# A change to a kernel

A Trainium2 kernel in raw Bass. Each change is traced through the code before it is run; then its result is given, and at the end why.

## The kernel

This version passes the check below. Parts that the changes do not touch are left out, as marked.

~~~python
import math
from contextlib import ExitStack
import numpy as np
import concourse.bass as bass
from concourse import mybir
F32 = mybir.dt.float32
F32R = mybir.dt.float32r
BF16 = mybir.dt.bfloat16
ALU = mybir.AluOpType
ACT = mybir.ActivationFunctionType
X = mybir.AxisListType.X
P = 128
EPS = 1e-5
BANK = 512
ds = bass.ds
def stepper(engine, semaphore, base=0):
# ... lines 17 to 24 left out
    engine.nop(nofuse=True)
def sbuf(nc, ctx, name, shape, dt=F32):
    return ctx.enter_context(nc.sbuf_tensor(name, shape, dt))
class Core:
    def __init__(self, nc, ctx, dram):
        self.nc, self.ctx, self.dram = nc, ctx, dram
        self.B, self.T, self.C = dram["x"].shape
        self.tiles = self.B * self.T // P
# ... lines 33 to 40 left out
        self.ps = ctx.enter_context(nc.psum_tensor("ps", [P, 8, BANK], F32))
# ... lines 42 to 44 left out
def semaphore(core, name):
    return core.ctx.enter_context(core.nc.semaphore(name))
class Norm:
    def __init__(self, core, ctx, name, n, groups=1):
        self.core, self.n = core, n
# ... lines 50 to 56 left out
def norm_moments(norm, dve, rows, use, group=0):
# ... lines 58 to 64 left out
def norm_rstd(norm, pool, use, group=0):
# ... lines 66 to 69 left out
    pool.tensor_tensor(norm.rstd[:, columns], norm.rstd[:, columns], norm.core.minus_half[:, 0:norm.n],
                       ALU.pow).then_inc(norm.inverse, 1)
# ... lines 72 to 80 left out
HEAD = 8
GROUP = 4
PARTS = 3
SCORE_PRODUCTS = ((0, 0), (1, 0), (2, 0), (0, 1), (1, 1), (0, 2))
STACK_HALF = 64
class Stacks:
    RING = 3
    LOADS = 2 * (PARTS + len(SCORE_PRODUCTS))
    def __init__(self, core, ctx, q_parts_dram, k_parts_dram, router):
        sb = lambda name, shape, dt=F32: sbuf(core.nc, ctx, name, shape, dt)
        self.k = sb("k_stacks", [P, self.RING, 2, core.T], BF16)
        self.q = sb("q_stacks", [P, self.RING, 2, core.T], BF16)
        self.v1 = sb("v_and_one", [P, self.RING, core.per_batch, GROUP, 32])
        pairs = GROUP * core.per_batch
        self.mx_half, self.mx = sb("maxima_of_halves", [P, 2, 2, 2, pairs // 2, 1]), sb("maxima", [P, pairs])
        self.neg_rest, self.neg_parts = sb("neg_max_rest", [pairs, P]), sb("neg_max_parts", [pairs, PARTS, P], BF16)
# ... lines 97 to 102 left out
        self.stored, self.third_part = semaphore(core, "qk_parts_stored"), semaphore(core, "qk_third_part")
        self.loaded = [semaphore(core, f"stack_loaded{r}") for r in range(self.RING)]
    def store(self, queue, b):
        heads = slice(b * GROUP * 4, (b + 1) * GROUP * 4)
        for which, dst in ((0, self.q_parts), (1, self.k_parts)):
            queue.wait_ge(self.third_part, 2 * b + which + 1)
            for part in range(PARTS):
                out = dst[part, heads] if which == 0 else dst[heads, part]
                queue.dma_start(out, self.parts[:, which, b, part, :]).then_inc(self.stored, 16)
    def load(self, queue, u, r, side):
        heads = ds(u * GROUP + 2 * side, 2)
        base = STACK_HALF * side
        row = base
        for n in range(PARTS, 0, -1):
            queue.dma_start(self.k[row:row + n * HEAD, r, :, :], self.kd[0:n * HEAD, heads]).then_inc(self.loaded[r], 16)
            row += n * HEAD
        for n, (_, part) in enumerate(SCORE_PRODUCTS):
            row = base + n * HEAD
            queue.dma_start(self.q[row:row + HEAD, r, :, :], self.qd[part, :, heads]).then_inc(self.loaded[r], 16)
def qkv_phase(core, v_units, o_units, stacks, padded_weights):
    nc, d, ps, PB, B = core.nc, core.dram, core.ps, core.per_batch, core.B
    C, T = core.C, core.T
    ONES = float(np.array([0x3F803F80], np.uint32).view(np.float32)[0])
    HT, QK, V = 0, 2, 6
    with ExitStack() as ctx:
        sb = lambda name, shape, dt=F32: sbuf(core.nc, ctx, name, shape, dt)
# ... lines 129 to 131 left out
        bv, bo = sb("b_v_rows", [P, C]), stacks.bo
        x_norm, u_norm = Norm(core, ctx, "x_norm", PB, B), Norm(core, ctx, "u_norm", PB, B)
        shift = sb("u_norm_shift", [P, B, PB])
        u, hn = stacks.u, v_units.rearrange("p u t c -> p (u t c)").rearrange("p (b t c) -> p b t c", b=B, c=C)
        hT = sb("hT", [P, 2, T])
        full = o_units.rearrange("p t u c -> p (t u c)").rearrange("p (w r t) -> p w r t", w=2, r=2)
        parts = stacks.parts = sb("qk_parts", [P, 2, B, PARTS, T], BF16)
        x_in = [semaphore(core, f"x_in{b}") for b in range(B)]
# ... lines 140 to 147 left out
        rest_made, third_part = semaphore(core, "qk_rest_made"), stacks.third_part
# ... lines 149 to 155 left out
        with nc.Block() as block:
            @block.sync
            def _(sp):
                rows = d["x"].rearrange("b (t p) c -> p b t c", p=P)
                for b in range(B):
# ... lines 161 to 163 left out
                stacks.store(sp, 0)
                sp.wait_ge(stacks.stored, 16 * 2 * PARTS)
                sp.wait_ge(stack_ones, 2 * stacks.RING)
                for side in range(2):
                    stacks.load(sp, 0, 0, side)
            @block.vector
            def _(dve):
# ... lines 171 to 191 left out
                def take_v(b):
                    dve.wait_ge(v_psum, b + 1)
                    v_rows = v_units[:, b * GROUP:(b + 1) * GROUP, :, :].rearrange("p g t c -> p t g c")
                    nc.vector.tensor_tensor(v_rows, ps[:, V:V + 2, :].rearrange("p k (t g c) -> p (k t) g c", g=GROUP, c=32),
                                            bv[:].rearrange("p (o g c) -> p o g c", o=1, g=GROUP).to_broadcast([P, PB, GROUP, 32]),
# ... lines 197 to 211 left out
                for b in range(B):
# ... lines 213 to 217 left out
            def _(pool):
# ... lines 219 to 224 left out
                pool.memset(stacks.v1[:], 0.0).then_inc(v1_zeroed, 1)
# ... lines 226 to 235 left out
                for b in range(B):
                    u_rstd(b)
                    if b + 2 < B:
                        norm_rstd(x_norm, pool, b + 2, b + 2)
                    if b == 0:
                        pool.wait_ge(v1_zeroed, 1)
                        pool.memset(stacks.v1[:, :, :, :, HEAD:HEAD + 1], 1.0).then_inc(v1_ones, 1)
                        pool.wait_ge(v1_ones, 1)
                        for r in range(stacks.RING):
                            for side in range(2):
                                row = STACK_HALF * side + 32
                                pool.memset(stacks.k[row:row + 32, r].bitcast(F32), ONES).then_inc(stack_ones, 1)
                                pool.wait_ge(stack_ones, 2 * r + side + 1)
            @block.scalar
            def _(act):
# ... lines 251 to 282 left out
                for b in range(B):
                    take_full(b)
                    if b + 1 < B:
                        take_hT(b + 1)
                    if b + 2 < B:
# ... lines 288 to 290 left out
            def _(pe):
# ... lines 292 to 302 left out
                for b in range(B):
                    pe.wait_ge(hT_ready, b + 1)
                    for which in range(2):
                        if b:
                            pe.wait_ge(qk_full, 2 * (b - 1) + which + 1)
                        for half in range(T // BANK):
                            ins = nc.tensor.matmul(ps[:, QK + 2 * which + half, :], w[:, which * C:(which + 1) * C],
                                                   hT[:, b % 2, half * BANK:(half + 1) * BANK], start=True, stop=True)
                        ins.then_inc(qk_psum, 1)
                    if b + 1 < B:
# ... lines 313 to 319 left out
def attention_phase(core, v_units, o_units, stacks, fp4_weights, router, expert_weights, later):
    nc, ps, PB, T = core.nc, core.ps, core.per_batch, core.T
    UNITS = core.B * 4
    RING = stacks.RING
    HALF = STACK_HALF
    NAT_ROWS = HEAD * len(SCORE_PRODUCTS)
    ROWS = NAT_ROWS + PARTS
    SCALE = 1.0 / math.sqrt(HEAD)
    HALVES = T // BANK
    QT = BANK // P
    PAIRS = GROUP * PB
    STEPS = HALVES * PB
    PT = 4
    S_RING, NAT, NAT_BUFS, PV = 3, 3, 2, 7
    ORDER = (0, 2, 1, 3)
    LAG = 2
    LOADS = stacks.LOADS
    EARLY = 7
    SPLIT = STEPS - 4
    cut = [EARLY + (PAIRS - EARLY) * k // SPLIT for k in range(SPLIT + 1)]
    jobs_at = [range(cut[k], cut[k + 1]) for k in range(SPLIT)] + [range(0, 1), range(1, 3), range(3, 5), range(5, EARLY)]
    def sequence(u):
        order = []
        for k in range(STEPS):
            if u + (1 if k < SPLIT else 2) < UNITS:
                order += [("max", j) for j in jobs_at[k]]
            if k == SPLIT and u + 1 < UNITS:
                order.append(("shift", 0))
            if k == LAG and u:
                order.append(("o", 1))
            if k == PB + LAG:
                order.append(("o", 0))
        return order
    first = [("max", j) for j in range(PAIRS)] + [("early", 0), ("shift", 0)] + [("early", j) for j in range(1, EARLY)]
    taken = {(-1, job): n for n, job in enumerate(first)}
    for u in range(UNITS):
# ... lines 356 to 361 stand in the diff
        sb = lambda name, shape, dt=F32: sbuf(core.nc, ctx, name, shape, dt)
        kst, qst, v1, loaded = stacks.k, stacks.q, stacks.v1, stacks.loaded
# ... lines 364 to 369 stand in the diff
        u_added = semaphore(core, "x_plus_u")
        shift_in = [semaphore(core, f"shift_loaded{r}") for r in range(RING)]
        nat_psum, nat_max = semaphore(core, "scores_by_query"), semaphore(core, "nat_free")
        mx_ready, shift = semaphore(core, "maxima_ready"), semaphore(core, "shift_steps")
# ... lines 374 to 380 stand in the diff
        last_turn = taken[UNITS - 2, ("shift", 0)]
        def units(engine, unit):
            for u in range(UNITS):
                unit(u, u // RING, u % RING, u % 2)
        def ahead(turn, r, n):
            return turn + (r + n) // RING, (r + n) % RING
        def exists(u):
            return u < UNITS
        def starts(u):
            return u == 0
        def rows_of(h):
            return HALF * (h // 2), h % 2
        def send_shift(sp, u, r):
            sp.wait_ge(shift, (u + 1) * PARTS)
            for part in range(PARTS):
                for side in range(2):
                    row = HALF * side + NAT_ROWS + part
                    sp.dma_start(qst[row:row + 1, r, :, :].rearrange("p h (t q) -> p (h t) q", q=P),
                                 neg_parts[side * PAIRS // 2:(side + 1) * PAIRS // 2, part, :]).then_inc(shift_in[r], 16)
        with nc.Block() as block:
            @block.sync
            def _(sp):
                for b in range(1, core.B):
                    stacks.store(sp, b)
                    if b < RING:
                        for side in range(2):
                            stacks.load(sp, b, b, side)
                sp.wait_ge(stacks.stored, 16 * 2 * PARTS * core.B)
                send_shift(sp, 0, 0)
                send_shift(sp, 1, 1)
                prefetch(sp, later)
                def unit(u, turn, r, odd):
                    if exists(u + 2) and not starts(u):
                        sp.wait_ge(s_psum, u * STEPS * GROUP)
                        for side in range(2):
                            stacks.load(sp, u + 2, (r + 2) % RING, side)
                    if exists(u + 1):
                        send_shift(sp, u + 1, (r + 1) % RING)
                for u in range(1, UNITS):
                    unit(u, u // RING, u % RING, u % 2)
            @block.gpsimd
            def _(pool):
                def copy_v(u):
                    if u >= RING:
                        pool.wait_ge(pv, (u - RING + 1) * STEPS + PV0)
                    pool.tensor_copy(v1[:, u % RING, :, :, 0:HEAD], v_units[:, u, :, :].rearrange(
# ... lines 427 to 445 stand in the diff
                    if c < router.POOL_ROWS:
# ... lines 447 to 453 stand in the diff
                    taken_by(turn)
                    p, t, half = j // (2 * PB), j // 2 % PB, j % 2
                    bank = NAT + 2 * buf
# ... lines 457 to 463 stand in the diff
                    taken_by(turn)
                    if sent is not None:
                        dve.wait_ge(*sent)
                    m = ps[0:PAIRS, NAT + 2 * buf, 0:P]
                    nc.vector.tensor_scalar(neg_parts[:, 0, :], m, -1.0, None, ALU.mult).then_inc(shift, 1)
                    dve.wait_ge(shift, u * PARTS + 1)
# ... lines 470 to 480 stand in the diff
                def unit(u, turn, r, odd):
                    for k in range(STEPS):
                        if k == SPLIT and exists(u + 1):
                            join_halves(odd ^ 1, turn_of(u, odd, ("max", PAIRS - 1))[0])
                        if exists(u + (1 if k < SPLIT else 2)):
                            for j in jobs_at[k]:
# ... lines 487 to 495 stand in the diff
                            if c == 0:
                                dve.wait_ge(u_added, 2)
                            router.wait_oT(dve, c)
                            nc.vector.tensor_copy(router.oT[:, c % 2, :], ps[:, CHUNK_OT, :]).then_inc(router.oT_ready, 1)
                            router.add(dve, c, CHUNK_OUT)
                            if c == router.FRONT - 1:
                                dve.wait_ge(fp4_weights.arrived, 16 * len(fp4_weights.loads))
                                fp4_round(dve, fp4_rounder, stepper(dve, fp4_rounded), fp4_weights.w[:], fp4_weights.w[:])
                for j in range(PAIRS):
                    maximum(0, j, *turn_of(-1, 0, ("max", j)))
                join_halves(0, turn_of(-1, 0, ("max", PAIRS - 1))[0])
                maximum(1, 0, *turn_of(-1, 0, ("early", 0)))
                split_maxima(0, None, *turn_of(-1, 0, ("shift", 0)))
                for j in range(1, EARLY):
                    maximum(1, j, *turn_of(-1, 0, ("early", j)))
                units(dve, unit)
                divide_o(UNITS - 1, 1, *turn_of(UNITS, 0, ("o", 1)))
            @block.scalar
            def _(act):
                act.sem_inc(s_free, S0)
                def take_o(u, half, before):
                    act.wait_ge(pv, u * STEPS + (half + 1) * PB + PV0)
# ... lines 518 to 523 stand in the diff
                            before = (u - 1, odd ^ 1, ("o", 0))
                            take_o(u - 1, 1, turn_of(*before)[0])
                        if k == PB + LAG:
                            take_o(u, 0, None if starts(u) else turn_of(u, odd, ("o", 1))[0])
                        act.wait_ge(pv, u * STEPS + k + 1)
                        for i, h in enumerate(ORDER):
# ... lines 530 to 542 stand in the diff
                    for side in range(2):
                        rows = slice(HALF * side, HALF * side + NAT_ROWS)
                        ins = nc.tensor.matmul(ps[:, NAT + 2 * buf + side, :], qst[rows, r, p, t * P:(t + 1) * P],
                                               kst[rows, r, p, half * BANK:(half + 1) * BANK], start=True, stop=True)
                    ins.then_inc(nat_psum, 1)
                def transpose_maxima(u, turn, buf):
                    free_turn(turn)
                    pe.wait_ge(mx_ready, u + 1)
                    nc.tensor.transpose(ps[0:PAIRS, NAT + 2 * buf, 0:P], mx[:], core.ident[:]).then_inc(nat_psum, 1)
                def products_with_v(u, r, k, first=True, second=True):
                    half, kb = divmod(k, PB)
                    if first:
                        pe.wait_ge(s_free, u * STEPS * GROUP + (k + 1) * GROUP + S0)
                        if k == 0:
                            pe.wait_ge(v_ready, u + 1)
                        if kb == 0 and not (starts(u) and half == 0):
                            pe.wait_ge(oT_out, 2 * u + half)
                    queries = slice(0 if first else BANK // 2, BANK if second else BANK // 2)
                    for h in range(GROUP):
                        ins = nc.tensor.matmul(ps[32 * h:32 * h + 32, PV, queries], v1[:, r, kb, h, :], probs[:, k % PT, h, queries],
# ... lines 563 to 565 left out
                def transpose_o(u, half, turn, buf):
                    free_turn(turn)
                    pe.wait_ge(oT_out, 2 * u + half + 1)
                    for t in range(QT):
                        ins = nc.tensor.transpose(ps[:, NAT + 2 * buf, t * P:(t + 1) * P], oT[:, t * P:(t + 1) * P], core.ident[:])
                    ins.then_inc(nat_psum, 1)
                def unit(u, turn, r, odd):
                    pe.wait_ge(shift_in[r], 16 * 2 * PARTS * (turn + 1))
                    for k in range(STEPS):
                        half, kb = divmod(k, PB)
                        n = 1 if k < SPLIT else 2
                        jobs = list(jobs_at[k]) if exists(u + n) else []
                        if k == SPLIT and exists(u + 2):
                            next_turn, next_r = ahead(turn, r, 2)
                            pe.wait_ge(loaded[next_r], 16 * LOADS * (next_turn + 1))
                        late = k % PB == LAG
                        for i, h in enumerate(ORDER):
                            pe.wait_ge(s_free, u * STEPS * GROUP + k * GROUP + i + 1)
                            base, p = rows_of(h)
                            rows = slice(base, base + ROWS)
                            nc.tensor.matmul(ps[:, (r + k + i) % S_RING, :], kst[rows, r, p, kb * P:(kb + 1) * P],
                                             qst[rows, r, p, half * BANK:(half + 1) * BANK],
                                             start=True, stop=True).then_inc(s_psum, 1)
                            if i != 1:
                                for j in jobs[i // 2:i // 2 + 1] if i < 3 else jobs[2:]:
                                    scores_by_query((r + n) % RING, j, *turn_of(u, odd, ("max", j)))
                            if late:
                                part = (i == 3, False)
                            else:
                                part = (i == 1, i == 3)
                            if k % PB == LAG + 1 and i == 0:
                                products_with_v(u, r, k - 1 - LAG, False, True)
                            if any(part):
                                if k >= LAG:
                                    products_with_v(u, r, k - LAG, *part)
                                elif not starts(u):
                                    products_with_v(u - 1, (r - 1) % RING, STEPS + k - LAG, *part)
                        if k == SPLIT and exists(u + 1):
                            transpose_maxima(u + 1, *turn_of(u, odd, ("shift", 0)))
                        if k == LAG and not starts(u):
                            transpose_o(u - 1, 1, *turn_of(u, odd, ("o", 1)))
                        if k == PB + LAG:
# ... lines 608 to 614 stand in the diff
                            router.project_o(pe, chunk_out[k], expert_weights.w_out, CHUNK_OUT, chunk_out[k] > 0)
                pe.wait_ge(loaded[0], 16 * LOADS)
                for j in range(PAIRS):
                    scores_by_query(0, j, *turn_of(-1, 0, ("max", j)))
                pe.wait_ge(loaded[1], 16 * LOADS)
                scores_by_query(1, 0, *turn_of(-1, 0, ("early", 0)))
                transpose_maxima(0, *turn_of(-1, 0, ("shift", 0)))
                for j in range(1, EARLY):
                    scores_by_query(1, j, *turn_of(-1, 0, ("early", j)))
                units(pe, unit)
                for k in range(STEPS - LAG, STEPS):
                    products_with_v(UNITS - 1, (UNITS - 1) % RING, k)
                transpose_o(UNITS - 1, 1, *turn_of(UNITS, 0, ("o", 1)))
class Router:
    TC = BANK // P
    SLOTS = 6
    FRONT = 6
    POOL_ROWS = 4
# ... lines 633 to 635 left out
        self.core, self.C = core, core.C
# ... lines 637 to 645 left out
        self.norm = Norm(self.core, ctx, "router", self.TC, self.CHUNKS)
# ... lines 647 to 654 left out
    def transpose_o(self, pe, c, o_units, bank, reused):
        b, half = divmod(c, 2)
        if reused:
            pe.wait_ge(self.oT_ready, c)
        for t in range(self.TC):
            ins = pe.transpose(self.core.ps[:, bank, self.tile(t)],
                               o_units[:, half * self.TC + t, b * GROUP:(b + 1) * GROUP, :].rearrange("p g c -> p (g c)"), self.core.ident[:])
# ... lines 662 to 669 left out
    def transpose_z(self, pe, c):
        if c < self.POOL_ROWS:
            pe.wait_ge(self.z_pool, c + 1)
        elif c in self.ACT_ROWS:
# ... lines 674 to 708 left out
    def take_zT(self, act, c, zb, zH):
# ... lines 710 to 712 left out
        act.copy(zb[:, c % 2, :], self.core.ps[:, self.z_bank(c), :]).then_inc(self.zb_ready, 1)
        act.copy(zH[:, c * BANK:(c + 1) * BANK], self.core.ps[:, self.z_bank(c), :]).then_inc(self.zH_done, 1)
# ... lines 715 to 730 left out
    def take_logits(self, dve, c, logits, rb):
        E = logits.shape[2]
        dve.wait_ge(self.lg_psum, c + 1)
        dve.tensor_tensor(logits[:, self.tiles(c), :], self.core.ps[:, self.LOGITS + c % 2, 0:self.TC * E].rearrange("p (t e) -> p t e", e=E),
                          rb[:].rearrange("p (o e) -> p o e", o=1).to_broadcast([P, self.TC, E]), ALU.add).then_inc(self.lg_done, 1)
    def deviation(self, pool, c):
        norm, shift = self.norm, self.shift[:, c, :]
# ... lines 738 to 749 left out
def router_phase(core, router, o_units, w, zH, zL, logits, wrT, rb, route, diff_weights):
    OT, OUT = 0, 2
    with ExitStack() as ctx:
        zb = sbuf(core.nc, ctx, "z_chunk_T", [P, 2, BANK])
        last = range(router.FRONT, router.CHUNKS)
        with core.nc.Block() as block:
            @block.tensor
            def _(pe):
                for c in last:
                    router.transpose_o(pe, c, o_units, OT + c % 2, False)
# ... lines 760 to 771 left out
            def _(act):
                for c in last:
                    router.wait_oT(act, c)
                    act.copy(router.oT[:, c % 2, :], core.ps[:, OT + c % 2, :]).then_inc(router.oT_ready, 1)
# ... lines 776 to 787 left out
            def _(dve):
                router.vector_rows(dve, 5)
                diff_weights.dots(dve)
                for n, c in enumerate(last):
# ... lines 792 to 813 left out
def transpose_jobs(core, name, arrived, loads, jobs):
    nc, ps = core.nc, core.ps
    BANKS = 8
    made = semaphore(core, name + "_transposed")
    out = [semaphore(core, name + "_copied_scalar"), semaphore(core, name + "_copied_vector")]
    steps, scalar, vector, last = [0, 0], [], [], []
    for n, (sources, dst, low) in enumerate(jobs):
# ... lines 821 to 826 left out
        elif n % 2 == 0:
# ... lines 828 to 837 left out
    with nc.Block() as block:
        @block.tensor
        def _(pe):
            if loads:
                pe.wait_ge(arrived, 16 * loads)
            for n, (sources, _dst, _low) in enumerate(jobs):
# ... lines 844 to 847 left out
                for i, src in enumerate(sources):
# ... lines 849 to 851 left out
        def _(act):
            for n in scalar:
                act.wait_ge(made, n + 1)
                nc.scalar.copy(jobs[n][1], bank(n)).then_inc(out[0], 1)
# ... lines 856 to 865 left out
class DifferentialRows:
    def __init__(self, core, ctx):
        self.core = core
        self.TC = BANK // P
        self.CHUNKS = core.tiles // self.TC
        sb = lambda name, shape, dt=F32: sbuf(core.nc, ctx, name, shape, dt)
        self.norm = Norm(core, ctx, "diff", self.TC, self.CHUNKS)
# ... lines 873 to 887 left out
        norm, tiles, shift = self.norm, self.tiles(c), self.shift[:, c, :]
# ... lines 889 to 910 left out
    def high(self, act, c):
        act.wait_ge(self.zT_psum, c + 1)
        self.core.nc.scalar.copy(self.zH[:, self.columns(c)], self.zT).then_inc(self.high_done, 1)
# ... lines 914 to 917 left out
class Route:
    GROUPS = 4
    def __init__(self, core, ctx, weight, logits):
        sb = lambda name, shape, dt=F32: sbuf(core.nc, ctx, name, shape, dt)
        N, E = core.tiles, logits.shape[2]
        self.core, self.weight, self.logits, self.E = core, weight, logits, E
# ... lines 924 to 941 left out
    def weights(self, dve, g):
# ... lines 943 to 947 left out
        for _ in range(2):
            step(dve.tensor_reduce(best, left, X, ALU.max))
            step(dve.tensor_tensor(eq, left, best.to_broadcast(wide), ALU.is_equal))
            step(dve.tensor_tensor(eq, eq, rank[:].to_broadcast(wide), ALU.mult))
            step(dve.tensor_reduce(best, eq, X, ALU.max))
            step(dve.tensor_tensor(hot, eq, best.to_broadcast(wide), ALU.is_equal))
# ... lines 954 to 959 left out
        E, I, _ = d["L0_ffn_Wg"].shape
# ... lines 961 to 976 left out
def experts_phase(core, raw, fp4, o_units, router, later, diff, diff_weights, maps):
    nc, d, ps, C = core.nc, core.dram, core.ps, core.C
    E, I, _ = d["L0_ffn_Wg"].shape
# ... lines 980 to 984 left out
    with ExitStack() as ctx:
        sb = lambda name, shape, dt=F32: sbuf(core.nc, ctx, name, shape, dt)
# ... lines 987 to 1005 left out
        router_phase(core, router, o_units, raw.w_out, zH, zL, logits, wrT, raw.rb, route, diff_weights)
# ... lines 1007 to 1013 left out
        job_at = {m: n for n, m in enumerate(job_slots)}
        choices = (NE + 5, 2 * NE + 5, 4 * NE + 5)
        assert len(job_slots) == len(diff_weights.jobs)
        with nc.Block() as block:
# ... lines 1018 to 1021 left out
            def _(pe):
                pe.sem_inc(y_psum, RING)
# ... lines 1024 to 1031 left out
                for c in range(CHUNKS):
                    for e in range(NE):
# ... lines 1034 to 1051 left out
                        if e == TRANSPOSES and c:
                            pe.wait_ge(diff_weights.taken, 1 + sum(m > slot for slot in job_slots))
# ... lines 1054 to 1074 left out
            def _(dve):
                dve.sem_inc(h_done, RING)
                dve.sem_inc(y_done, 1)
# ... lines 1078 to 1116 left out
class DifferentialWeights:
    INIT = 0.8 - 0.6 * math.exp(-0.3)
    BANK_USED = 7
    def __init__(self, core, ctx):
        d, C = core.dram, core.C
        H, DH = d["L1_attn_lambda_q1"].shape
        self.core, self.H, self.DH, self.C = core, H, DH, C
        sb = lambda name, shape: sbuf(core.nc, ctx, name, shape)
# ... lines 1125 to 1139 left out
        self.made, self.taken, self.Mh_ready = semaphore(core, "diff_w_psum"), semaphore(core, "diff_w_taken"), semaphore(core, "M_head_ready")
        self.jobs = [(self.maps, i) for i in range(H // 2)] + [(self.out_transposes, i) for i in range(H // 2)]
        self.jobs += [(self.projections, i) for i in range(H // 4)] + [(self.value_transposes, i) for i in range(H // 2)]
        self.ps = core.ps[:, self.BANK_USED, :]
    def place_projections(self, ctx):
        sb = lambda name, shape, dt=F32: sbuf(self.core.nc, ctx, name, shape, dt)
        C = self.C
# ... lines 1147 to 1160 left out
    def take_first_M(self, pool):
        pool.wait_ge(self.taken, 1 + self.H // 2)
        self.take_M(pool, 0, 0, 0)
    def place_lambda(self, ctx):
        sb = lambda name, shape: sbuf(self.core.nc, ctx, name, shape)
# ... lines 1166 to 1179 left out
    def negative(self, dve):
# ... lines 1181 to 1186 left out
        dve.tensor_copy(self.rep[:], lam[:].to_broadcast([self.H, P])).then_inc(self.steps, 1)
# ... lines 1188 to 1190 left out
    def take_lambda(self, dve):
        dve.wait_ge(self.lam_psum, 1)
        dve.tensor_copy(self.nlam[:], self.ps[:, 0:self.H]).then_inc(self.taken, 1)
    def produce(self, n, pe):
        if n == 0:
            pe.wait_ge(self.arrived, 16 * len(self.loads))
        pe.wait_ge(self.taken, n + 1)
# ... lines 1198 to 1205 left out
    def keep(self, n, to, source, act, scale=1.0):
        act.wait_ge(self.made, n + 1)
        act.mul(to, source, scale).then_inc(self.taken, 1)
# ... lines 1209 to 1221 left out
    def out_transposes(self, n, i, pe=None, act=None, dve=None):
# ... lines 1223 to 1225 left out
        if dve:
# ... lines 1227 to 1231 left out
            ins.then_inc(self.taken, 1)
# ... lines 1233 to 1248 left out
def differential_phase(core, raw, fp4, fp4_weights, rows, maps, out):
    nc, d, ps, PB, B, T, C = core.nc, core.dram, core.ps, core.per_batch, core.B, core.T, core.C
    H, DH = d["L1_attn_lambda_q1"].shape
    HALVES = T // BANK
    G = BANK // P
    T_BANK, F, UY, O = 4, 5, 6, 7
    with ExitStack() as ctx:
        sb = lambda name, shape, dt=F32: sbuf(core.nc, ctx, name, shape, dt)
        W, Wh, Mh, nlam = raw.W, raw.Wh, raw.Mh, raw.nlam
        zH, zL = (v.rearrange("p (b t) -> p b t", b=B) for v in (rows.zH, rows.zL))
        norm, diff_rows = rows.norm, rows
# ... lines 1260 to 1267 left out
        I, J = fp4.I, fp4.J
# ... lines 1269 to 1281 left out
        tail = LastTiles(core, ctx, fp4, f_norm, (B - 1) * PB)
# ... lines 1283 to 1291 left out
        Mh_ready, Wh_ready, z_split, DT_split = raw.Mh_ready, semaphore(core, "WG_head_ready"), semaphore(core, "z_tiles_split"), semaphore(core, "DT_low_ready")
# ... lines 1293 to 1300 left out
        S0, D0, DT0, DTP0, UP0, U0, Y0, YP0, O0, OP0, DL0 = 2, 2, 2, 3, 2, 1, 1, 1, 1, 5, 1
        def heads(engine, slot, finish):
            for it in range(B * H):
                last, own, next_head = divmod(it - 1, H), divmod(it, H), divmod(it + 1, H)
                for t in range(PB):
                    slot(it, it % 2, t, last if it else None, own, next_head if it + 1 < B * H else None, it >= FIRST, it > FIRST)
# ... lines 1307 to 1313 left out
        with nc.Block() as block:
            @block.tensor
            def _(pe):
                pe.wait_ge(f_padded, 1)
                for s, n in ((y_psum, YP0), (dt_psum, DTP0), (u_psum, UP0), (o_psum, OP0)):
                    pe.sem_inc(s, n)
                def make_y(it, parity, q, groups, z_batch):
                    half, m = divmod(q, 2)
# ... lines 1322 to 1326 left out
                    columns = slice(half * BANK, (half + 1) * BANK)
# ... lines 1328 to 1363 left out
                def fp4_turn(tile, turn):
                    pe.wait_ge(f_free, tile * TURNS + turn + 1)
                    if turn == TURN_Z:
                        pe.wait_ge(zs, (tile + 1) * Z_STEPS)
                        ins = nc.tensor.transpose(ps[:, F, 0:P], f_z4[:, 0, :], core.ident[:])
                    elif turn == TURN_GATE:
                        ins = nc.tensor.matmul(ps[:, F, 0:I], f_z4T[:], fp4.wg[:, 0:I], start=True, stop=True)
                    elif turn == TURN_UP:
                        ins = nc.tensor.matmul(ps[:, F, 0:I], f_z4T[:], fp4.wu[:, 0:I], start=True, stop=True)
                    elif turn == TURN_HT:
# ... lines 1374 to 1386 left out
                def slot(it, parity, t, last, own, next_head, starts, ends):
# ... lines 1388 to 1393 left out
                    for m in range(2):
# ... lines 1395 to 1399 left out
                        halves = [slice(c * BANK, (c + 1) * BANK) for c in range(HALVES)]
                        for c, keys in enumerate(halves):
# ... lines 1402 to 1405 left out
                        for c, keys in enumerate(halves):
# ... lines 1407 to 1430 left out
                def finish():
                    it = B * H
# ... lines 1433 to 1436 left out
                    pe.wait_ge(s_free, 2 * n + S0)
# ... lines 1438 to 1472 left out
            def _(act):
                for s, n in ((s_free, S0), (dt_out, DT0)):
                    act.sem_inc(s, n)
                def high_y(it, parity, q):
                    half, m = divmod(q, 2)
                    act.wait_ge(y_psum, it * 4 + q + 1 + YP0)
                    nc.scalar.copy(yH[:, m, half * BANK:(half + 1) * BANK], ps[:, y_bank(it, q), :]).then_inc(yH_ready, 1)
                def copy_DT(n, t, um, j):
# ... lines 1481 to 1483 left out
                    if j == 1:
                        act.wait_ge(DT_split, n + DL0)
                        nc.scalar.copy(raw.DT_whole[:], ps[:, T_BANK, :])
                    nc.scalar.copy((DT, DT_high)[j][:, t // G, :, (t % G) * P:(t % G + 1) * P],
                                   ps[:, T_BANK, :].rearrange("p (k q) -> p k q", q=P)).then_inc(dt_out, 1)
                def copy_u(um, g):
                    act.wait_ge(u_psum, um + 1 + UP0)
                    act.wait_ge(o_psum, um * G + 1)
                    nc.scalar.copy(uH[:, g, :], ps[:, UY, :]).then_inc(u_high, 1)
# ... lines 1493 to 1500 left out
                def fp4_turns(it, t, starts, ends):
                    if ends and t == 0:
                        tile = it - FIRST - 1
                        act.wait_ge(f_psum, tile * TURNS + TURN_Z + 1)
                        nc.scalar.copy(f_z4T[:], ps[:, F, 0:P]).then_inc(f_free, 1)
# ... lines 1506 to 1510 left out
                    if ends and t == 5:
                        tile = it - FIRST - 1
                        act.wait_ge(f_psum, tile * TURNS + TURN_HT + 1)
                        nc.scalar.copy(f_h4T[:], ps[:, F, 0:J * P]).then_inc(f_free, 1)
# ... lines 1515 to 1544 left out
                def finish():
                    it = B * H
# ... lines 1547 to 1575 left out
            def _(dve):
                nc.vector.memset(f_h4[:, :, I:], 0.0).then_inc(f_padded, 1)
                for s, n in ((D_ready, D0), (y_free, Y0), (u_free, U0), (o_free, O0), (f_free, 1)):
                    dve.sem_inc(s, n)
                def low_y(it, parity, q):
                    half, m = divmod(q, 2)
                    cols = slice(half * BANK, (half + 1) * BANK)
# ... lines 1583 to 1592 left out
                def combine(n, t, h):
                    dve.wait_ge(s_free, 2 * n + 2 + S0)
# ... lines 1595 to 1638 left out
                def fp4_scaled(buf, x, steps):
                    nc.vector.tensor_tensor(blocked(buf.scaled[:]), rows(x[:]), buf.inverse[:].to_broadcast(wide(buf)),
# ... lines 1641 to 1650 left out
                def fp4_out(buf, out, steps):
                    nc.vector.tensor_tensor(rows(out), blocked(buf.scaled[:]), buf.scale[:].to_broadcast(wide(buf)),
# ... lines 1653 to 1664 left out
                def start_tile(it, t):
# ... lines 1666 to 1669 left out
                    elif t == 6:
# ... lines 1671 to 1681 left out
                    elif t == 7:
# ... lines 1683 to 1692 left out
                def end_tile(it, t):
# ... lines 1694 to 1707 left out
                    elif t == 3:
# ... lines 1709 to 1718 left out
                    elif t == 6:
# ... lines 1720 to 1725 left out
                def slot(it, parity, t, last, own, next_head, starts, ends):
                    n = it * PB + t
                    dve.sem_inc(slot_begun, 1)
# ... lines 1729 to 1761 left out
                def finish():
                    it = B * H
                    n = (it - 1) * PB
                    add_last = lambda k: add(n + k, k, B - 1, k % G)
                    dve.sem_inc(slot_begun, 1)
# ... lines 1767 to 1812 left out
            def _(pool):
# ... lines 1814 to 1825 left out
                def weight(n, t):
# ... lines 1827 to 1832 left out
                    step(pool.tensor_tensor(root[:, c], mean[:, c], core.minus_half[:, 0:1], ALU.pow))
                    pool.tensor_tensor(root[:, c], root[:, c], inv[:, t, 0:1], ALU.mult).then_inc(weigh, 1)
                def tile_rstd(tile):
# ... lines 1836 to 1838 left out
                    pool.tensor_tensor(f_rstd[:], f_rstd[:], core.minus_half[:, 0:1], ALU.pow).then_inc(f_rsteps, 1)
# ... lines 1840 to 1854 left out
                def weights_of_two(n, t):
# ... lines 1856 to 1861 left out
                    step(pool.tensor_tensor(root[:, c], mean[:, c], core.minus_half[:, 0:2], ALU.pow))
# ... lines 1863 to 1875 left out
                pool.sem_inc(DT_split, DL0)
# ... lines 1877 to 1879 left out
            def _(sp):
                stored = semaphore(core, "x_stored")
                out_tiles = out.rearrange("b (t p) c -> p (b t) c", p=P)
                def store(first, n):
                    sp.dma_start(out_tiles[:, first:first + n, :], core.x[:, first:first + n, :]).then_inc(stored, 16)
# ... lines 1885 to 1893 left out
                sp.wait_ge(stored, 16 * (B - 1 + 1 + (PB - G) // 2))
# ... lines 1895 to 1900 left out
    def __init__(self, core, ctx, name, n, rows=1):
# ... lines 1902 to 1938 left out
        I = d["L1_ffn_w_gate"].shape[0]
# ... lines 1940 to 1953 left out
        I = core.dram["L1_ffn_w_gate"].shape[0]
        J = -(-I // P)
        self.I, self.J = I, J
# ... lines 1957 to 1961 left out
class LastTiles:
    def __init__(self, core, ctx, fp4, norm, first):
        self.core, self.fp4, self.first, self.norm = core, fp4, first, norm
# ... lines 1965 to 1967 left out
        I, J, C, G = fp4.I, fp4.J, core.C, self.G
        sb = lambda name, shape, dt=F32: sbuf(core.nc, ctx, name, shape, dt)
# ... lines 1970 to 2023 left out
    def copy_z(self, act, g):
        act.wait_ge(self.z_psum, g + 1)
        act.copy(self.z4T[:], self.core.ps[:, self.Z, :]).then_inc(self.zT_ready, 1)
# ... lines 2027 to 2032 left out
    def copy_h(self, act, n):
        act.wait_ge(self.h_psum, n + 1)
        act.copy(self.h4T[:, n % 2, :], self.core.ps[:, self.HT + n % 2, 0:self.fp4.J * P]).then_inc(self.hT_free, 1)
# ... lines 2036 to 2042 left out
        t, I = n % self.G, self.fp4.I
# ... lines 2044 to 2067 left out
def program(nc, args, out):
# ... lines 2069 to 2071 left out
    with ExitStack() as ctx:
        core = Core(nc, ctx, dram)
# ... lines 2074 to 2083 left out
        o_units = core.arena[:, units * core.per_batch * 32:].rearrange("p (t u c) -> p t u c", t=core.per_batch, c=32)
        q_parts = nc.dram_tensor("q_parts_dram", [PARTS, units * GROUP, HEAD, core.T], BF16, kind="Internal").ap()
        k_parts = nc.dram_tensor("k_parts_dram", [units * GROUP, PARTS, HEAD, core.T], BF16, kind="Internal").ap()
        expert_weights = ExpertWeights(core, ctx)
        with ExitStack() as attention:
            stacks = Stacks(core, attention, q_parts, k_parts, router)
# ... lines 2090 to 2110 left out
~~~

## The check

Each version is built for the chip and then run in the instruction-level simulator with its race detector on. The run must end, and the outputs must be finite and agree with the reference within bounds. A version can fail by a data race, a semaphore race, a deadlock, NaN or inf, wrong values, a read of memory that it has not written, or a refusal by the build. The simulator fills memory that was never written with NaN and refuses most reads of bytes that still belong to an earlier tile.

## Change 1, to the kernel above

~~~diff
--- before.py
+++ after.py
@@ -356,6 +356,10 @@
         for job in sequence(u):
             taken[u, job] = len(taken)
     taken[UNITS, ("o", 1)] = len(taken)
+    scalar_turns = sorted(t for (u, job), t in taken.items() if job[0] == "o" and u - job[1] < UNITS - 1)
+    scalar_done = {t: n + 1 for n, t in enumerate(scalar_turns)}
+    def vector_done(turn):
+        return turn + 1 - sum(t <= turn for t in scalar_turns)
     def turn_of(u, odd, job):
         return taken[u, job], taken[u, job] % NAT_BUFS
     with ExitStack() as ctx:
@@ -364,6 +368,10 @@
         probs = sb("probs", [P, PT, GROUP, BANK])
         oT = sb("oT", [P, BANK])
         recip = sb("recip", [P, HALVES, QT, GROUP, 1])
+        o_rows, o_inverse = sb("o_rows", [P, HALVES, QT * GROUP, HEAD + 1]), sb("o_inverse", [P, HALVES, QT * GROUP, 1])
+        minus_one = sb("minus_one", [P, QT * GROUP, 1])
+        o_copied, o_inverted, o_made = semaphore(core, "o_rows_copied"), semaphore(core, "o_inverse_ready"), semaphore(core, "o_rows_normed")
+        ones_set = semaphore(core, "minus_one_set")
         mx_half, mx, neg_rest, neg_parts = stacks.mx_half, stacks.mx, stacks.neg_rest, stacks.neg_parts
         fp4_rounder = Fp4Buffers(core, ctx, "fp4_weights", fp4_weights.n, 3)
         fp4_rounded = semaphore(core, "fp4_weights_rounded")
@@ -374,7 +382,7 @@
         s_psum, s_free = semaphore(core, "scores_by_key"), semaphore(core, "scores_free")
         pv, oT_out = semaphore(core, "probs_free"), semaphore(core, "oT_copied")
         norm, v_ready = semaphore(core, "o_norm_steps"), semaphore(core, "v_unit_ready")
-        S0, NAT0, PV0 = S_RING, NAT_BUFS, PT
+        S0, PV0 = S_RING, PT
         CHUNK_OT, CHUNK_OUT = NAT + 1, NAT + 3
         chunk_T = {2 * c: c for c in range(router.FRONT)}
         chunk_out = {2 * c + 1: c for c in range(router.FRONT)}
@@ -427,19 +435,35 @@
                         "p t (h d) -> p t h d", d=HEAD)).then_inc(v_ready, 1)
                 def lower_parts(u, turn):
                     pool.wait_ge(shift, u * PARTS + 1)
-                    pool.wait_ge(nat_max, turn + 1 + NAT0)
+                    pool.wait_ge(nat_max, vector_done(turn))
                     pool.tensor_copy(neg_parts[:, 1, :], neg_rest[:]).then_inc(shift, 1)
                     pool.wait_ge(shift, u * PARTS + 2)
                     pool.tensor_tensor(neg_parts[:, 2, :], neg_rest[:], neg_parts[:, 1, :], ALU.subtract).then_inc(shift, 1)
+                def normalize(u, half):
+                    n = 2 * u + half
+                    pool.wait_ge(o_copied, n + 1)
+                    pool.tensor_tensor(o_inverse[:, half], o_rows[:, half, :, HEAD:HEAD + 1], minus_one[:], ALU.pow).then_inc(o_inverted, 1)
+                    pool.wait_ge(o_inverted, n + 1)
+                    out = o_units[:, half * QT:(half + 1) * QT, u, :].rearrange("p t (h d) -> p t h d", d=HEAD)
+                    by_tile = lambda v: v.rearrange("p (t h) c -> p t h c", h=GROUP)
+                    pool.tensor_tensor(out, by_tile(o_rows[:, half, :, 0:HEAD]),
+                                       by_tile(o_inverse[:, half]).to_broadcast([P, QT, GROUP, HEAD]), ALU.mult).then_inc(o_made, 1)
                 copy_v(0)
                 pool.tensor_tensor(core.x[:], core.x[:], stacks.u[:], ALU.add).then_inc(u_added, 1)
                 pool.wait_ge(u_added, 1)
                 pool.tensor_tensor(core.x[:], core.x[:], stacks.bo[:].rearrange("p (o c) -> p o c", o=1).to_broadcast(
                     [P, core.tiles, core.C]), ALU.add).then_inc(u_added, 1)
                 lower_parts(0, turn_of(-1, 0, ("shift", 0))[0])
+                pool.wait_ge(stacks.stored, 16 * 2 * PARTS * core.B)
+                pool.memset(minus_one[:], -1.0).then_inc(ones_set, 1)
+                pool.wait_ge(ones_set, 1)
                 for u in range(UNITS - 1):
                     copy_v(u + 1)
+                    if u:
+                        normalize(u - 1, 1)
                     lower_parts(u + 1, turn_of(u, u % 2, ("shift", 0))[0])
+                    normalize(u, 0)
+                normalize(UNITS - 2, 1)
                 pool.wait_ge(u_added, 2)
                 for c in range(router.FRONT):
                     router.deviation(pool, c)
@@ -447,7 +471,6 @@
                         router.pool_rows(pool, c)
             @block.vector
             def _(dve):
-                dve.sem_inc(nat_max, NAT0)
                 def taken_by(turn):
                     dve.wait_ge(nat_psum, turn + 1)
                 def maximum(own, j, turn, buf):
@@ -457,7 +480,7 @@
                     nc.vector.tensor_reduce(mx_half[:, own, half, :, p * PB + t, :], ps[:, bank:bank + 2, :],
                                             X, ALU.max).then_inc(nat_max, 1)
                 def join_halves(own, last):
-                    dve.wait_ge(nat_max, last + 1 + NAT0)
+                    dve.wait_ge(nat_max, vector_done(last))
                     flat = lambda half: mx_half[:, own, half].rearrange("p x j o -> p (x j o)")
                     nc.vector.tensor_tensor(mx[:], flat(0), flat(1), ALU.max).then_inc(mx_ready, 1)
                 def split_maxima(u, sent, turn, buf):
@@ -470,11 +493,10 @@
                     nc.vector.scalar_tensor_tensor(neg_rest[:], m, -1.0, neg_parts[:, 0, :],
                                                    ALU.mult, ALU.subtract).then_inc(nat_max, 1)
                 def divide_o(u, half, turn, buf):
-                    m = 2 * u + half
                     taken_by(turn)
                     o = ps[:, NAT + 2 * buf, :].rearrange("p (t h c) -> p t h c", t=QT, h=GROUP)
                     nc.vector.reciprocal(recip[:, half], o[:, :, :, HEAD:HEAD + 1]).then_inc(norm, 1)
-                    dve.wait_ge(norm, m + 1)
+                    dve.wait_ge(norm, half + 1)
                     out = o_units[:, half * QT:(half + 1) * QT, ds(u, 1), :].rearrange("p t o (h d) -> p (t o) h d", d=HEAD)
                     nc.vector.tensor_tensor(out, o[:, :, :, 0:HEAD], recip[:, half].to_broadcast([P, QT, GROUP, HEAD]),
                                             ALU.mult).then_inc(nat_max, 1)
@@ -487,9 +509,7 @@
                                 maximum(odd ^ (k < SPLIT), j, *turn_of(u, odd, ("max", j)))
                         if k == SPLIT and exists(u + 1):
                             split_maxima(u + 1, (shift_in[r], 16 * 2 * PARTS * (turn + 1)), *turn_of(u, odd, ("shift", 0)))
-                        if k == LAG and not starts(u):
-                            divide_o(u - 1, 1, *turn_of(u, odd, ("o", 1)))
-                        if k == PB + LAG:
+                        if k == PB + LAG and not exists(u + 1):
                             divide_o(u, 0, *turn_of(u, odd, ("o", 0)))
                         if k in chunk_out and not exists(u + 1):
                             c = chunk_out[k]
@@ -518,6 +538,13 @@
                     if before is not None:
                         act.wait_ge(nat_psum, before + 1)
                     nc.scalar.copy(oT[:], ps[:, PV, :]).then_inc(oT_out, 1)
+                def copy_o(u, half, turn, buf):
+                    n = 2 * u + half
+                    act.wait_ge(nat_psum, turn + 1)
+                    if n >= 2:
+                        act.wait_ge(o_made, n - 1)
+                    o = ps[:, NAT + 2 * buf, :].rearrange("p (x c) -> p x c", c=32)
+                    act.copy(o_rows[:, half], o[:, :, 0:HEAD + 1]).then_inc(o_copied, 1)
                 def unit(u, turn, r, odd):
                     for k in range(STEPS):
                         if k == LAG and not starts(u):
@@ -530,13 +557,21 @@
                             act.wait_ge(s_psum, u * STEPS * GROUP + k * GROUP + i + 1)
                             nc.scalar.activation(probs[:, k % PT, h, :], ps[:, (r + k + i) % S_RING, :], ACT.Exp,
                                                  scale=SCALE).then_inc(s_free, 1)
+                            if i == 0 and k == LAG + 1 and not starts(u):
+                                copy_o(u - 1, 1, *turn_of(u, odd, ("o", 1)))
+                            if i == 0 and k == PB + LAG + 1 and exists(u + 1):
+                                copy_o(u, 0, *turn_of(u, odd, ("o", 0)))
                 units(act, unit)
                 take_o(UNITS - 1, 1, turn_of(UNITS - 1, 0, ("o", 0))[0])
             @block.tensor
             def _(pe):
                 pe.sem_inc(pv, PV0)
                 def free_turn(turn):
-                    pe.wait_ge(nat_max, turn + 1)
+                    last = turn - NAT_BUFS
+                    if last in scalar_done:
+                        pe.wait_ge(o_copied, scalar_done[last])
+                    elif last >= 0:
+                        pe.wait_ge(nat_max, vector_done(last))
                 def scores_by_query(r, j, turn, buf):
                     p, t, half = j // (2 * PB), j // 2 % PB, j % 2
                     free_turn(turn)
@@ -608,7 +643,8 @@
                             transpose_o(u, 0, *turn_of(u, odd, ("o", 0)))
                         if k in chunk_T and not exists(u + 1):
                             if k == 0:
-                                pe.wait_ge(nat_max, last_turn + 1 + NAT0)
+                                pe.wait_ge(nat_max, vector_done(last_turn))
+                                pe.wait_ge(o_made, 2 * (UNITS - 4))
                                 pe.wait_ge(expert_weights.arrived, 16 * len(expert_weights.loads))
                             router.transpose_o(pe, chunk_T[k], o_units, CHUNK_OT, chunk_T[k] > 0)
                         if k in chunk_out and not exists(u + 1):
~~~

### Trace

1. Hunks in order.
 - Host tables: `scalar_turns`, `scalar_done`, `vector_done`.
 - New SBUF: `o_rows` [128,2,16,9], `o_inverse` [128,2,16,1], `minus_one` [128,16,1]. Four new semaphores.
 - `NAT0` is removed, with DVE's `sem_inc(nat_max, NAT0)`.
 - Pool: `lower_parts` wait renumbered, `normalize` added, wait on `stored`, memset, calls in the unit loop.
 - DVE: `join_halves` wait renumbered, `norm` count becomes `half + 1`, `divide_o` kept only for the last unit.
 - ACT: `copy_o`, called at k = LAG+1 and PB+LAG+1.
 - PE: `free_turn` split over two semaphores. The wait before the chunk transposes is renumbered, and a wait on `o_made` is added.

2. Sizes. B is not printed as a number. FRONT = 6 chunks, two per batch, cover batches 0 to 2, and `2 * (UNITS - 4)` leaves one batch out, which fits B = 4, UNITS = 16. With T = 1024: PB = 8, STEPS = 16, PAIRS = 32, SPLIT = 12. The new SBUF is 1152 + 128 + 64 = 1344 bytes per partition. The growth is small and the total cannot be formed.

3. Does the table split turns as the engines do? The condition is `u - job[1] < UNITS - 1`. Key (u, o 0) passes for u ≤ 14. Key (u, o 1) concerns unit u-1 and passes for u ≤ 15. Key (16, o 1) gives 15, so it is a vector turn, as is (15, o 0). ACT calls `copy_o(u - 1, 1)` for u = 1..15 and `copy_o(u, 0)` while `exists(u + 1)`, so u ≤ 14. DVE keeps `divide_o(15, 0)` and `divide_o(15, 1)`. The two sides agree. ACT's order is (0,0), (0,1), (1,0), ..., which is the order of the sorted turns, so `scalar_done` of copy n is n+1.

4. Does `nat_max` count right? Each vector turn increments once: the `tensor_reduce`, the `scalar_tensor_tensor`, or the final multiply of `divide_o`. DVE walks the turns in `sequence` order. `vector_done(t)` is the number of vector turns up to t, with base 0. The removed initial 2 was used by `free_turn`, `lower_parts`, `join_halves` and the `last_turn` wait, and all four are rewritten. For turns 0 and 1, `last` is negative and no wait is needed.

5. Is a PSUM bank overwritten early? Buffer `turn % 2` was last used at turn-2. If that was scalar, PE waits for exactly its `o_copied`; otherwise for every vector turn up to it. An "o" turn uses only bank NAT+2·buf. The odd bank's previous user was an earlier turn of that buffer, which PE awaited before writing the "o" turn. So when PE refills both banks, both readers are finished. ACT reads bank 3 or 5 with no other engine on that bank until then, so the collision rule in the Trainium skill's page "PSUM — Partial Sum Buffer" is respected.

6. Last unit: the chunks use banks 4 and 6. `vector_done(last_turn)` covers every "max" turn, because unit 14 issues none after SPLIT (`u + 2 < UNITS` is false). Later "o" turns touch only 3 and 5. The turns there are shift, (15, o 1), (15, o 0), (16, o 1). The last waits `o_copied` for (15, o 1), which is 30, the total number of copies.

7. Are `o_units` bytes ready for PE's chunk transposes? Chunks 0..5 read units 0..11. Pool's order is (0,0); (0,1), (1,0); (1,2nd half), (2,0); and so on, with n = 2u + half rising by one each time. `o_made` ≥ 24 means n = 0..23, units 0..11 complete. Units 12 to 15 are read by `router_phase`, in a later Block; how a Block ends is not in the printed lines, but the prior version's DVE writes needed the same end.

8. Data reuse in `o_rows`: copy n overwrites the half used by n-2. `act.wait_ge(o_made, n - 1)` requires n-1 normalizations, that is 0..n-2. For n = 2 it is 1, for n = 29 it is 28. `o_inverse[:, half]` is rewritten after `o_copied` n+1, which itself follows `o_made` n-1, so Pool's earlier read is complete. Within `normalize`, the multiply waits `o_inverted` n+1, so a read after a Pool write has its semaphore.

9. Who may still own the new SBUF bytes? `qk_parts` comes from the qkv ExitStack, while batches 1..3 are stored from it during attention, so a new buffer may overlay bytes still being read by DMA. The memset of `minus_one` follows Pool's `wait_ge(stacks.stored, 16 * 2 * PARTS * core.B)`, the full count. ACT's first `copy_o(0, 0)` has no such wait. Its `nat_psum` comes from PE in unit 0, after `pe.wait_ge(shift_in[r], ...)` at 96. Those shift DMAs are issued by SP only after SP's own full wait on `stored`. The order is transitive and closed. `o_inverse` follows `o_copied`.

10. Could the new waits form a cycle? Middle trip u = 5. Pool does copy_v(6), normalize(4,1), lower_parts(6), normalize(5,0). normalize(4,1) needs ACT at k = 3 of unit 5. lower_parts(6) needs DVE at k = 12. normalize(5,0) needs ACT at k = 11. All come in time order. `copy_o(4,1)`, n = 9, needs `o_made` 8, done early in Pool's trip 4. `copy_o(5,0)`, n = 10, needs 9, done at the end of trip 4, after lower_parts(5) in unit 4.

11. PE side of step 10: `transpose_o(4,1)` ends step k = 2 as turn t. At k = 3 there are two jobs (cut 13 to 15): t+1 after i = 0, t+2 after i = 2. The latter waits `o_copied`. ACT needs the score k = 3, i = 0, issued earlier, turn t, the `pv` count from products with V that PE issued by k = 1, and the `o_made` 8 of step 10. At k = 11 there are three jobs (29 to 32), with t+2 again after i = 2. No cycle appears. PE's wait for 24 at unit 15, k = 0 needs Pool's trip 12, long satisfied. First trip: the `stored` wait in Pool comes after lower_parts(0), while the stores depend on qkv results and SP, not on Pool.

12. Shapes and legality. ACT reads [128,16,9] of a bank seen as (16,32), and writes [128,16,9]. The 16 rows are (t h), since each 128-column transpose holds four heads of 32. Pool's pow takes [128,16,1] three times, all in SBUF, satisfying the rule that GpSimd cannot touch PSUM; `norm_rstd` already uses pow there. The multiply is [128,4,4,8] on all operands. Column 8 holds the sum made by the ones in `v1`, so the power -1 is its reciprocal. Exp and copy need no further operand.

13. `norm`: DVE increments it only in the two remaining divides, giving 1 then 2, matching `half + 1`. `join_halves` at unit u subtracts the "o" turns already passed, so its wait equals DVE's own completed vector turns, and the mx inputs are finished.

14. Forecast: no fault is found. The riskiest new access is ACT's first write to `o_rows` over bytes that stores may still read, closed by SP's full `stored` wait before `send_shift(sp, 0, 0)` and PE's `shift_in` wait. The remaining doubt is SBUF space and unseen lines. The version should pass.

Verdict before the run: it passes the check (chance of passing: 88 in 100).

### Result

The version passed the check.

## Why change 1 passed

A near version failed with a data race:

~~~text
RaceCondition: Single-core race (core 0)
READ(qk_parts) without proper synchronization with prior op WRITE(minus_one) which is Pool instruction #42, but this READ is only synchronized with Pool instructions through #41. The current op is SDMA packets on HWDGE queue of SP (qSPDynamicHW) engines 0,1,2,3,4,5,6,7,8,9,10,11,12,13,14,15 (#85 on engine 0).
Prior Instruction I-1081 :  PL Memset out=[dt.float32@minus_one_set:[[16, 128], [1, 16]]] mode=Const constant=3212836864  update:S[minus_one_set]++1
[cut]
~~~

From that version to this one:

~~~diff
--- before.py
+++ after.py
@@ -449,6 +449,4 @@
                     pool.tensor_tensor(out, by_tile(o_rows[:, half, :, 0:HEAD]),
                                        by_tile(o_inverse[:, half]).to_broadcast([P, QT, GROUP, HEAD]), ALU.mult).then_inc(o_made, 1)
-                pool.memset(minus_one[:], -1.0).then_inc(ones_set, 1)
-                pool.wait_ge(ones_set, 1)
                 copy_v(0)
                 pool.tensor_tensor(core.x[:], core.x[:], stacks.u[:], ALU.add).then_inc(u_added, 1)
@@ -457,4 +455,7 @@
                     [P, core.tiles, core.C]), ALU.add).then_inc(u_added, 1)
                 lower_parts(0, turn_of(-1, 0, ("shift", 0))[0])
+                pool.wait_ge(stacks.stored, 16 * 2 * PARTS * core.B)
+                pool.memset(minus_one[:], -1.0).then_inc(ones_set, 1)
+                pool.wait_ge(ones_set, 1)
                 for u in range(UNITS - 1):
                     copy_v(u + 1)
~~~

The easiest place to break was the new SBUF. `qk_parts` is allocated in the `ExitStack` of `qkv_phase`, yet `stacks.store(sp, b)` for batches from 1 on still reads it by DMA inside `attention_phase`. A buffer allocated there can lie on the same bytes, and the message shows that `minus_one` did: READ(`qk_parts`) by the SP queue against the earlier WRITE(`minus_one`), Pool's memset.

In the near version that memset came before `copy_v(0)`, with nothing printed ordering it against the stores. In this version it follows `pool.wait_ge(stacks.stored, 16 * 2 * PARTS * core.B)`, the full count for every store. The Trainium skill's DMA page gives the rule: the data has landed only once the full increment has arrived, so the reads are over.

The other new buffers needed no line of their own. ACT's first `copy_o` needs a turn that PE issues in unit 0, after `pe.wait_ge(shift_in[r], ...)`; SP sends those shift DMAs only after its own wait for the same count. `o_inverse` is written after `o_copied`. Whether those two also lie on `qk_parts` is not printed.

The slot handover holds because `free_turn` waits on `o_copied` or on `nat_max`, whichever belongs to the engine that emptied that buffer.

On a chip. No chip run of this version is shown, and a pass in the simulator leaves that open.

The trace in hindsight. The forecast was right. Step 9 decided it: it asked whether `qk_parts` still owned the bytes and closed `minus_one`, `o_rows` and `o_inverse` separately. The near version's message confirms the overlap for `minus_one`.

Step 10 is false in "All come in time order": Pool runs lower_parts(6), which needs DVE at k = 12, before normalize(5,0), which needs ACT's copy at k = 11. Its conclusion stands: the first copy that waits for normalize(5,0) is copy_o(6,0), n = 12, in the next unit.

Recounted and sound: 1344 bytes in step 2, 30 copies in step 6, 24 for units 0 to 11 in step 7.

Step 2 inferred B and T, on which steps 6, 7, 10 and 11 rest; step 7 left the end of a Block to unseen code. The result settles the doubt over SBUF space.

To carry over. When a change adds a buffer to a phase that starts while DMAs still read an earlier phase's released buffer, find for each new buffer's first write the full-count wait that puts it after those reads, on its own engine or through a chain of waits.
